# A change to a kernel

A Trainium2 kernel in raw Bass for eight cores. Each change is traced through the code before it is run; then its result is given, and at the end why.

## The inputs

From the reference program:

~~~python
kernel_name = 'mk_sandwich_d1_jaxref_1024_47e4a7'
def setup_inputs(seed: int = 0):
    np.random.seed(seed)
    _w = jnp.asarray
    def _L0_attn_setup():
        import jax, jax.numpy as jnp
        import numpy as np
        DIM = 1024
        HEADS = 16
        DIM_HEAD = 64
        B, S = (4, 2048)
        key = jax.random.key(seed)
        ks = jax.random.split(key, 6)
        sd = 1.0 / np.sqrt(DIM)
        return {'latents': jax.random.normal(ks[0], (B, S, DIM), dtype=jnp.float32), 'ln_gamma': jnp.ones((DIM,), dtype=jnp.float32), 'ln_beta': jnp.zeros((DIM,), dtype=jnp.float32), 'Wq': jax.random.normal(ks[1], (DIM, HEADS * DIM_HEAD), dtype=jnp.float32) * sd, 'Wk': jax.random.normal(ks[2], (DIM, HEADS * DIM_HEAD), dtype=jnp.float32) * sd, 'Wv': jax.random.normal(ks[3], (DIM, HEADS * DIM_HEAD), dtype=jnp.float32) * sd, 'Wo': jax.random.normal(ks[4], (HEADS * DIM_HEAD, DIM), dtype=jnp.float32) * sd}
    _L0_attn_in = _L0_attn_setup()
    def _L0_ffn_setup():
        import jax, jax.numpy as jnp
        import numpy as np
        DIM = 1024
        def _reference_tuple_inner(x, W_r, W_k, W_v, mu_r, mu_k):
            B, T, C = x.shape
            x_prev = jnp.concatenate([jnp.zeros((B, 1, C), x.dtype), x[:, :-1, :]], axis=1)
            xr = mu_r * x + (1.0 - mu_r) * x_prev
            xk = mu_k * x + (1.0 - mu_k) * x_prev
            r = jax.nn.sigmoid(jnp.einsum('btc,dc->btd', xr, W_r))
            k = jnp.einsum('btc,dc->btd', xk, W_k)
            k_act = jnp.square(jax.nn.relu(k))
            out = r * jnp.einsum('btc,dc->btd', k_act, W_v)
            new_state = x[:, -1, :]
            return (out, new_state)
        key = jax.random.key(seed)
        ks = jax.random.split(key, 6)
        B, T, C = (8, 2048, DIM)
        x = jax.random.normal(ks[0], (B, T, C), dtype=jnp.float32)
        s = 1.0 / np.sqrt(C)
        W_r = jax.random.uniform(ks[1], (C, C), jnp.float32, -s, s)
        W_k = jax.random.uniform(ks[2], (C, C), jnp.float32, -s, s)
        W_v = jax.random.uniform(ks[3], (C, C), jnp.float32, -s, s)
        mu_r = jax.random.uniform(ks[4], (C,), jnp.float32)
        mu_k = jax.random.uniform(ks[5], (C,), jnp.float32)
        return {'x': x, 'W_r': W_r, 'W_k': W_k, 'W_v': W_v, 'mu_r': mu_r, 'mu_k': mu_k}
    _L0_ffn_in = _L0_ffn_setup()
    _d = {
        "L0_attn_latents": _L0_attn_in["latents"],
        "L0_attn_ln_gamma": _L0_attn_in["ln_gamma"],
        "L0_attn_ln_beta": _L0_attn_in["ln_beta"],
        "L0_attn_Wq": _L0_attn_in["Wq"],
        "L0_attn_Wk": _L0_attn_in["Wk"],
        "L0_attn_Wv": _L0_attn_in["Wv"],
        "L0_attn_Wo": _L0_attn_in["Wo"],
        "L0_ffn_W_r": _L0_ffn_in["W_r"],
        "L0_ffn_W_k": _L0_ffn_in["W_k"],
        "L0_ffn_W_v": _L0_ffn_in["W_v"],
        "L0_ffn_mu_r": _L0_ffn_in["mu_r"],
        "L0_ffn_mu_k": _L0_ffn_in["mu_k"],
    }
    _x0 = _d["L0_attn_latents"]
    _d["L0_attn_latents"] = jax.random.normal(jax.random.fold_in(jax.random.key(seed), 1), (8, 4096, 1024), dtype=_x0.dtype)
    del _x0
    return _d
~~~

## The kernel

This version passes the check below. Parts that the changes do not touch are left out, as marked.

~~~python
import numpy as np
import concourse.bass as bass
import concourse.mybir as mybir
from concourse.bass_utils import run_bass_kernel_spmd
F32 = mybir.dt.float32
BF16 = mybir.dt.bfloat16
U8 = mybir.dt.uint8
AF = mybir.ActivationFunctionType
ALU = mybir.AluOpType
AX = mybir.AxisListType
EPS = 1e-5
S, D = 4096, 1024
CT = D // 128
NT = S // 128
NCH = S // 512
NP = 8
P1 = 3
P2 = NP - P1
NITEM = NP * 16
NB = NITEM * 8
NU = NITEM * 16
SC = 3
EB = 6
VLAG = 2
FB = 6
ATT_END = 8 * P1 * 16
def item_of(i):
    if i < P1 * 16:
        return i // 16, i % 16
    j = i - P1 * 16
    return P1 + (j % (2 * P2)) // 2, 2 * (j // (2 * P2)) + j % 2
TAIL_BANKS = 4
LAG_O = 13
# ... lines 34 to 112 left out
GROUPS, SLOTS = make_groups()
REAL = [x for x in GROUPS if x[0] is not None]
KIND_OF = [x[3:] for x in REAL]
G_OF = {x[3:]: x[0] for x in REAL}
TAIL = min(x[0] for x in REAL if x[1] is None)
ENDS = {}
# ... lines 119 to 121 left out
ENDS_AT = {x[3:]: x[2] for x in GROUPS if x[1] is not None}
LATE = [x for x in GROUPS if x[1] is None]
def bank_of(g):
    return 7 if g < TAIL else (g - TAIL) % TAIL_BANKS
EV_OF = []
# ... lines 127 to 131 left out
T_OF, T_KIND, T_COUNT = {}, [], []
# ... lines 133 to 137 left out
TH_AT = {}
# ... lines 139 to 188 left out
W_SEQ = []
# ... lines 190 to 205 left out
def norm_range(p):
    if p < P1:
        return 4 * p, 4 * p + 4
    return (4 * P1, 4 * P1 + 15) if p == P1 else (4 * P1 + 15, 4 * NP)
def bias_range(p):
    if p < P1:
        return p, 1
    return P1 + P2 * (p - P1), P2
def bias_of(i):
    pair, q = item_of(i)
    return pair if pair < P1 or q < 8 else pair + P2
FIN_ALL = ("fin", P1 + 1)
XS_END = [G_OF[("vb", ch, 3)] for ch in range(NCH)]
XS_END += [next(x[0] for x in REAL if x[3] == "kq" and x[4:7] == (NP - 1, ch, 1)) for ch in range(NCH)]
COST = {"sq": 0.45, "ksq": 0.45, "os": 1.1, "vs": 1.1, "B": 0.9, "C": 0.8, "C2": 1.4, "D": 0.9,
        "X": 1.05, "Y": 1.05, "Z": 0.3, "E": 0.9}
def pieces(grp):
    kind = grp[3]
    if kind == "kq":
        return [("sq", grp[7], grp[0])]
    out = []
    if kind == "k":
        out.append(("ksq", grp[4], grp[5]))
    for what in followups(grp):
        out.append(what)
        if what[0] == "C":
            out.append(("C2",) + what[1:])
    return out
DELAY = {"B": (("os", 1), 2), "C": (("B", None), 5), "C2": (("C", None), 0), "D": (("C2", None), 2),
         "E": (("vs", 1), 2)}
FIRST = {"os": "B", "C": "D", "vs": "E"}
def plan_pieces():
    plan, mixes, queue = [], [], []
    put = {}
    def may_go(what, b):
        kind, c, k = what[0:3]
        if kind in DELAY:
            (before, ec), delay = DELAY[kind]
            if put.get((before, c, k) if ec is None else (before, c, k, ec), NB * 2) + delay > b:
                return False
        i = 4 * c + k - 2
        return kind not in FIRST or i < 0 or (FIRST[kind], i // 4, i % 4) in put
    for b in range(NB + 8):
        step = (b - 9) % 8 if b >= 9 else 7
        room = 1.95 - (0.75, 1.1, 1.05, 1.05, 0.55, 0, 0, 0)[step]
        now = []
        for grp in ENDS.get(b, ()):
            if grp[0] is not None and EV_OF[grp[0]][0] == "d":
                room -= 0.75
            for what in pieces(grp):
                if what[0] in ("sq", "ksq"):
                    now.append(what)
                    room -= COST[what[0]]
                elif what[0] in ("X", "Y", "Z"):
                    mixes.append(what)
                else:
                    queue.append(what)
        for todo in (mixes, queue):
            skipped = set()
            for what in list(todo):
                if what[0] in skipped or room < 0.6 * COST[what[0]]:
                    skipped.add(what[0])
                elif what[0] in ("X", "Y", "Z") or may_go(what, b):
                    room -= COST[what[0]]
                    put[what] = b
                    todo.remove(what)
                    now.append(what)
                else:
                    skipped.add(what[0])
        plan.append(now)
    plan[-1] += mixes + queue
    return plan
PLAN = plan_pieces()
def build_nc():
    nc = bass.Bass("TRN2", target_bir_lowering=False)
    x_h = nc.dram_tensor("x", [S, D], F32, kind="ExternalInput").ap()
    w1_h = nc.dram_tensor("w1", [128, CT * 640], F32, kind="ExternalInput").ap()
    w2a_h = nc.dram_tensor("w2a", [128, CT * 512], F32, kind="ExternalInput").ap()
    w2b_h = nc.dram_tensor("w2b", [128, CT * 1920], F32, kind="ExternalInput").ap()
    wf_h = {n: nc.dram_tensor(n, [128, CT * D], F32, kind="ExternalInput").ap()
            for n in ("wo", "wr", "wk", "wv")}
    gam_h = nc.dram_tensor("gamma", [128, CT], F32, kind="ExternalInput").ap()
    bet_h = nc.dram_tensor("beta", [128, CT], F32, kind="ExternalInput").ap()
    mur_h = nc.dram_tensor("mur", [128, CT], F32, kind="ExternalInput").ap()
    muk_h = nc.dram_tensor("muk", [128, CT], F32, kind="ExternalInput").ap()
    out_h = nc.dram_tensor("out", [S, D], F32, kind="ExternalOutput").ap()
    xt_hbm = nc.dram_tensor("xt_h", [NCH * 128, CT * 512], BF16, kind="Internal").ap()
    qt_hbm = nc.dram_tensor("qt_h", [NP * 128, S], BF16, kind="Internal").ap()
    attn_hbm = nc.dram_tensor("attn_h", [D, S], BF16, kind="Internal").ap()
    xn_hbm = nc.dram_tensor("xn_h", [S, D], BF16, kind="Internal").ap()
    wf_hbm = {n: nc.dram_tensor(n + "_b", [128, CT * D], BF16, kind="Internal").ap()
              for n in ("wo", "wr", "wk", "wv")}
    def sem(name):
        return nc.alloc_semaphore(name)
    def sems(name, n):
        return [sem(f"{name}{i}") for i in range(n)]
    d_x = sems("d_x", 4)
    d_w1 = sem("d_w1")
    d_w2a = sem("d_w2a")
    d_w2b = sem("d_w2b")
    d_wc = sem("d_wc")
    d_wb = sem("d_wb")
    d_xt = sem("d_xt")
    d_xs = sems("d_xs", 2)
    d_qs = sems("d_qs", 3)
    d_q = sems("d_q", 3)
    d_at = sems("d_at", 2)
    d_at3 = sem("d_at3")
    d_wl = sems("d_wl", 2)
    d_acc = sems("d_acc", 4)
    d_x1w = sems("d_x1w", 4)
    d_xn = sems("d_xn", 2)
    d_tr = sems("d_tr", CT)
    d_out = sems("d_out", 4)
    s_const = sem("s_const")
    s_one = sem("s_one")
    s_id = sem("s_id")
    s_stat = sem("s_stat")
    s_rstd = sem("s_rstd")
# ... lines 325 to 343 left out
    s_fmm = sem("s_fmm")
    s_fev = sem("s_fev")
# ... lines 346 to 348 left out
    s_n3 = sem("s_n3")
# ... lines 350 to 354 left out
    s_mix = sem("s_mix")
    s_ksq = sem("s_ksq")
    s_a5 = sem("s_a5")
    s_r5 = sem("s_r5")
    s_n5 = sem("s_n5")
    fence = nc.alloc_sbuf_tensor("fence", [128, 212800], U8)
    base = 16512
    def at(name, cols, dtype, offset):
        return nc.alloc_sbuf_tensor_at(name, [128, cols], dtype, offset=base + offset)
    k1_sb = at("k1_sb", P1 * S, BF16, 0)
    v1_sb = at("v1_sb", NT * P1 * 128, BF16, 24576)
    k2_sb = at("k2_sb", P2 * S, BF16, 49152)
    v2_sb = at("v2_sb", NT * P2 * 128, BF16, 90112)
    w2b_sb = at("w2b_sb", CT * 1920, BF16, 131072)
    w2a_sb = at("w2a_sb", CT * 512, BF16, 161792)
    w1_sb = at("w1_sb", CT * 640, BF16, 169984)
    exp_sb = at("exp_sb", EB * 1024, BF16, 180224)
    xall_sb = at("xall_sb", NCH * CT * 512, BF16, 49152)
    x_sb = at("x_sb", 4 * D, F32, 114688)
    xa_sb = at("xa_sb", EB * D, BF16, 180224)
    xs_sb = [at("xs0_sb", CT * 512, BF16, 169984), at("xs1_sb", CT * 512, BF16, 161792)]
    at3_sb = at("at3_sb", CT * 512, BF16, 0)
    xr_sb = at("xr_sb", CT * 512, BF16, 8192)
    xk_sb = at("xk_sb", CT * 512, BF16, 16384)
    rt_sb = at("rt_sb", 4 * D, BF16, 24576)
    kact_sb = at("kact_sb", CT * 512, BF16, 32768)
    wf_sb = [at("wf0_sb", CT * D, BF16, 131072), at("wf1_sb", CT * D, BF16, 147456)]
    xnT_sb = at("xnT_sb", CT * 528, BF16, 163840)
    T_sb = [at(f"T{i}_sb", D, F32, o) for i, o in enumerate((172288, 40960, 45056, 192512 + 7168))]
    k1r_sb = at("k1r_sb", 2 * 512, BF16, 176384)
    o6 = 192512
    os_sb = at("os_sb", 512, F32, o6)
    rec_sb = at("rec_sb", 256, F32, o6 + 2048)
    attb_sb = at("attb_sb", 512, BF16, o6 + 3072)
    q_sb = at("q_sb", 3 * 512, BF16, o6 + 4096)
    qst_sb = at("qst_sb", 3 * 512, BF16, o6 + 7168)
    sq_sb = at("sq_sb", 4 * 512, BF16, o6 + 10240)
    xn_sb = [at("xn0_sb", D, BF16, o6 + 11264), at("xn1_sb", D, BF16, o6 + 14336)]
    tmp_sb = at("tmp_sb", 1024, BF16, o6 + 16384)
    ident_sb = at("ident_sb", 128, BF16, o6 + 18432)
    onesw = at("onesw", 32, BF16, o6 + 18688)
    ones_f = at("ones_f", 128, F32, o6 + 18752)
    qm_sb = at("qm_sb", 32, F32, o6 + 19264)
    rf_sb = at("rf_sb", 80, F32, o6 + 16384)
    gcol = at("gcol", CT, F32, o6 + 16704)
    bcol = at("bcol", CT, F32, o6 + 16736)
    const = at("const", 16, F32, o6 + 19392)
    msk_c, half_c, nhalf_c, ceps2_c = (const[:, 0:4], const[:, 4:9], const[:, 9:10], const[:, 10:11])
    km_sb = at("km_sb", 10, F32, o6 + 19456)
    prod_sb = at("prod_sb", 5, F32, o6 + 19520)
    root_sb = at("root_sb", 5, F32, o6 + 19552)
    bias_cols = at("bias_cols", P1 + 2 * P2, F32, o6 + 19968)
    mur_c = [at("mur_c", CT, F32, o6 + 19616), at("mur1_c", CT, F32, o6 + 19648)]
    muk_c = [at("muk_c", CT, F32, o6 + 19680), at("muk1_c", CT, F32, o6 + 19712)]
    st_sb = at("st_sb", 24, F32, o6 + 19744)
    mv_sb = at("mv_sb", 12, F32, o6 + 19840)
    ve_sb = at("ve_sb", 6, F32, o6 + 19904)
    rs_sb = at("rs_sb", 6, F32, o6 + 19936)
    st2_sb = at("st2_sb", 72, F32, 178432)
    ps = nc.alloc_psum_tensor("ps", [128, 4096], F32)
    ln = [{"st": [st2_sb[:, 36 * p + 12 * k:36 * p + 12 * k + 12] for k in range(3)],
           "mv": [mv_sb[:, 6 * p + 2 * k:6 * p + 2 * k + 2] for k in range(3)],
           "ve": [ve_sb[:, 3 * p + k:3 * p + k + 1] for k in range(3)],
           "rs": [rs_sb[:, 3 * p + k:3 * p + k + 1] for k in range(3)]} for p in range(2)]
    xnT3 = xnT_sb[:].rearrange("p (c t) -> p c t", t=528)
    def n_dma(i, k):
        return 16 * (i // k + 1)
    def bank(g, n=512):
        return ps[:, 512 * bank_of(g):512 * bank_of(g) + n]
    def x_chunk(ch, c, n0=0, n=512):
        o = (ch * CT + c) * 512 + n0
        return xall_sb[:, o:o + n]
    def k_at(p, c0, n):
        if p < P1:
            return k1_sb[:, p * S + c0:p * S + c0 + n]
        return k2_sb[:, (p - P1) * S + c0:(p - P1) * S + c0 + n]
    def v_at(p, kt, j):
        if p < P1:
            o = kt * P1 * 128 + p * 128 + 32 * j
            return v1_sb[:, o:o + 32]
        o = kt * P2 * 128 + (p - P1) * 128 + 32 * j
        return v2_sb[:, o:o + 32]
    def q_index(p, ch):
        return p * NCH + ch if p < P1 else P1 * NCH + P2 * ch + p - P1
    def m_of_q(n):
        if n < P1 * NCH:
            return 2 * n + 1
        return 2 * P1 * NCH + P2 * NCH + n - P1 * NCH
    def wait_emptied(e, g):
        who, n = EV_OF[g]
        e.wait_ge(s_fea if who == "a" else s_fev, n)
    def wait_t_free(e, n):
        if n >= 4:
            kind, c, t = T_KIND[n - 4]
            if kind == "o":
                e.wait_ge(s_xn, 4 * c + t + 1)
                e.wait_ge(d_x1w[n % 4], 16 * T_COUNT[n - 4])
            else:
                e.wait_ge(d_out[n % 4], 16 * T_COUNT[n - 4])
    def t_half(n, ec):
        return T_sb[n % 4][:, 512 * ec:512 * ec + 512]
    def qst_at(n):
        return qst_sb[:, (n % 3) * 512:(n % 3 + 1) * 512]
    def wait_qst_free(e, n):
        if n >= 3:
            e.wait_ge(d_qs[n % 3], n_dma(n - 3, 3))
            e.wait_ge(s_sq, m_of_q(n - 3) + 1)
    def run_sync(e):
        for i in range(NT):
            if i >= 4:
                e.wait_ge(s_xa, i - 3)
            e.dma_start(out=x_sb[:, (i % 4) * D:(i % 4 + 1) * D],
                        in_=x_h[i * 128:(i + 1) * 128, :]).then_inc(d_x[i % 4], 16)
        def q_load(n):
            p, q0 = item_of(2 * n)
            e.wait_ge(d_qs[n % 3], n_dma(n, 3))
            if n >= 3:
                e.wait_ge(s_sct, 32 * (n - 2))
            e.dma_start(out=q_sb[:, (n % 3) * 512:(n % 3 + 1) * 512],
                        in_=qt_hbm[p * 128:(p + 1) * 128, q0 * 256:q0 * 256 + 512]
                        ).then_inc(d_q[n % 3], 16)
        def attn_store(i):
            p, q = item_of(i)
            e.wait_ge(s_att, i + 1)
            e.dma_start(out=attn_hbm[p * 128:(p + 1) * 128, q * 256:(q + 1) * 256],
                        in_=attb_sb[:, (i % 2) * 256:(i % 2 + 1) * 256]).then_inc(d_at[i % 2], 16)
        def xs_load(n):
            if n == 0:
                e.wait_ge(s_pv, NT)
            elif n == 1:
                e.wait_ge(s_fmm, G_OF[("fin", P1 - 1)] + 1)
            else:
                e.wait_ge(s_fmm, XS_END[n - 2] + 1)
            e.wait_ge(d_xt, 16 * NCH)
            ch = n % NCH
            e.dma_start(out=xs_sb[n % 2][:], in_=xt_hbm[ch * 128:(ch + 1) * 128, :]
                        ).then_inc(d_xs[n % 2], 16)
        def at3_load(c):
            n = P1 * 16 + 2 * P2 * (c + 1)
            for s in range(2):
                e.wait_ge(d_at[s], 16 * n // 2)
            if c == 0:
                e.wait_ge(s_vs, ATT_END)
            else:
                e.wait_ge(s_fmm, G_OF[("o", c - 1, 3, 1)] + 1)
            e.dma_start(out=at3_sb[:].rearrange("p (c t) -> p c t", t=512),
                        in_=attn_hbm[:, c * 512:(c + 1) * 512].rearrange("(c p) t -> p c t", p=128)
                        ).then_inc(d_at3, 16)
        def weight_load(n):
            name, wc, buf, before = W_SEQ[n]
            if before is None:
                e.wait_ge(s_fmm, (XS_END[NCH - 1] if n == 0 else G_OF[FIN_ALL]) + 1)
                e.wait_ge(d_wb, 16 * 32)
            else:
                e.wait_ge(s_fmm, before + 1)
            for k in range(CT):
                e.dma_start(out=wf_sb[buf][:, k * D:(k + 1) * D],
                            in_=wf_hbm[name][:, k * D:(k + 1) * D]).then_inc(d_wl[buf], 16)
        def transposes(c):
            for s in range(2):
                e.wait_ge(d_xn[s], 32 * (c + 1))
            if c == 0:
                wait_emptied(e, G_OF[FIN_ALL])
            else:
                e.wait_ge(s_mix, c)
            for k in range(CT):
                e.dma_start_transpose(out=xnT_sb[:, k * 528 + 16:k * 528 + 528],
                                      in_=xn_hbm[c * 512:(c + 1) * 512, k * 128:(k + 1) * 128]
                                      ).then_inc(d_tr[k], 16)
# ... lines 524 to 528 left out
        for n, (_, _, _, before) in enumerate(W_SEQ):
# ... lines 530 to 554 left out
        rest = [n for n in range(len(W_SEQ)) if n in w_at.get(NB + 1, ())]
# ... lines 556 to 561 left out
        for s in range(4):
            e.wait_ge(d_out[s], 16 * max(T_COUNT[n] for n in range(s, len(T_KIND), 4) if T_KIND[n][0] == "v"))
    def run_scalar(e):
        e.wait_ge(s_const, 1)
        e.wait_ge(d_wc, 64)
        def rstd(i):
            e.wait_ge(s_stat, i + 1)
            sc = rs_sb[:, i % 4:i % 4 + 1]
            if i >= 4:
                e.wait_ge(s_xa, i - 3)
            e.activation(sc, mv_sb[:, 2 * (i % 4) + 1:2 * (i % 4) + 2], AF.Ln, scale=1.0 + EPS,
                         bias=ceps2_c)
            e.drain()
            e.activation(sc, sc, AF.Exp, scale=-0.5).then_inc(s_rstd, 1)
        def turned(ch, c):
            n = ch * CT + c
            e.wait_ge(s_tr, n + 1)
            e.activation(x_chunk(ch, c), ps[:, (n % 3) * 512:(n % 3 + 1) * 512], AF.Identity,
                         scale=gcol[:, c:c + 1], bias=bcol[:, c:c + 1]).then_inc(s_tev, 1)
        def key_or_query(ch, r):
            m = 2 * ch + r
            e.wait_ge(s_pq, m + 1)
            src = ps[:, (4 + r) * 512:(5 + r) * 512]
            if r == 0:
                dst = k_at(0, ch * 512, 512)
            else:
                wait_qst_free(e, ch)
                dst = qst_at(ch)
            e.activation(dst, src, AF.Copy).then_inc(s_pqe, 1)
        def value(ch, t):
            kt = 4 * ch + t
            e.wait_ge(s_pv, kt + 1)
            e.activation(v1_sb[:, kt * P1 * 128:(kt + 1) * P1 * 128],
                         ps[:, (6 + kt % 2) * 512:(6 + kt % 2) * 512 + P1 * 128],
                         AF.Copy).then_inc(s_pve, 1)
# ... lines 597 to 609 left out
        def gate(g, c, t, ec):
            if c >= 1:
                wait_emptied(e, G_OF[("v", c - 1, t, ec)])
            e.wait_ge(s_fmm, g + 1)
            e.activation(rt_sb[:, t * D + ec * 512:t * D + ec * 512 + 512], bank(g), AF.Tanh,
                         scale=0.5).then_inc(s_fea, 1)
        for u in range(NU):
# ... lines 617 to 620 left out
            elif u == 16 * (P1 * 16 + 4 * 2 * P2):
                e.wait_ge(s_bias, P1 + 2)
            if u % 2 == 0 and u >= EB:
                e.wait_ge(s_vs, (u - EB) // 2 + 1)
            e.wait_ge(s_sct, u + 1)
            k = bias_of(u // 16)
            e.activation(exp_sb[:, (u % EB) * 1024:(u % EB + 1) * 1024],
                         ps[:, (u % SC) * 1024:(u % SC + 1) * 1024], AF.Exp,
                         bias=bias_cols[:, k:k + 1], scale=0.125).then_inc(s_exp, 1)
        for u in range(NU, NU + 16):
            for g, _, _, _, c, t, ec in TH_AT.get(u, ()):
                gate(g, c, t, ec)
        for g, _, _, kind, c, *rest in LATE:
            if kind == "o":
                t, ec = rest
                n = T_OF[("o", c, t)]
                if ec == 0:
                    wait_t_free(e, n)
                e.wait_ge(s_fmm, g + 1)
                e.activation(t_half(n, ec), bank(g), AF.Copy).then_inc(s_fea, 1)
            elif kind == "r":
                gate(g, c, *rest)
            elif kind == "k":
                i = 8 * c + rest[0]
                e.wait_ge(s_ksq, i - 1)
                e.wait_ge(s_fmm, g + 1)
                e.activation(k1r_sb[:, (i % 2) * 512:(i % 2 + 1) * 512], bank(g),
                             AF.Relu).then_inc(s_fea, 1)
    def run_vector(e):
        e.memset(onesw[:], 1.0)
        e.memset(ones_f[:], 1.0)
        e.memset(half_c, 0.5)
        e.memset(nhalf_c, -0.5)
        e.memset(ceps2_c, EPS * EPS)
        e.memset(msk_c, 0.0)
        e.drain()
        for j in range(4):
            e.memset(const[32 * j:32 * j + 32, j:j + 1], 1.0 / 32.0)
        e.drain().then_inc(s_const, 1)
        def norm_column(n, count):
            e.wait_ge(s_pn, count)
            return e.reduce_max(qm_sb[:, n:n + 1], ps[:, 3 * 512:4 * 512], axis=AX.X)
        for i in range(NT + 1):
            if i < NT:
                e.wait_ge(d_x[i % 4], n_dma(i, 4))
                st = st_sb[:, 12 * (i % 2):12 * (i % 2) + 12]
                for half in range(2):
                    e.bn_stats(st[:, 6 * half:6 * half + 6],
                               x_sb[:, (i % 4) * D + half * 512:(i % 4) * D + half * 512 + 512])
                e.drain()
                e.bn_aggr(mv_sb[:, 2 * (i % 4):2 * (i % 4) + 2], st).then_inc(s_stat, 1)
            if i >= 1:
                k = i - 1
                if k >= EB:
                    e.wait_ge(s_tr, CT * ((k - EB) // 4 + 1))
                e.wait_ge(s_rstd, k + 1)
                e.tensor_scalar(xa_sb[:, (k % EB) * D:(k % EB + 1) * D],
                                x_sb[:, (k % 4) * D:(k % 4 + 1) * D],
                                mv_sb[:, 2 * (k % 4):2 * (k % 4) + 1], rs_sb[:, k % 4:k % 4 + 1],
                                ALU.subtract, ALU.mult).then_inc(s_xa, 1)
            if i in (17, 25):
                norm_column((i - 17) // 8, (i - 17) // 8 + 1).then_inc(s_pnr, 1)
        def fin_parts(p):
            n0, n1 = norm_range(p)
            e.drain()
            for j in range(4):
                op = e.tensor_scalar_mul(rf_sb[:, j:4 * (n1 - n0):4], qm_sb[:, n0:n1], msk_c[:, j:j + 1])
            op.then_inc(s_rf, 1)
        def fin_max(p, src):
            if p < P1:
                return e.reduce_max(km_sb[:, 0:2], src[:, 0:16].rearrange("p (c r) -> p r c", r=2), axis=AX.X)
            nk = P2 * NCH if p == P1 else 0
            if nk:
                e.reduce_max(km_sb[:, 0:P2], src[:, 0:nk].rearrange("p (c r) -> p r c", r=P2), axis=AX.X)
            return e.reduce_max(km_sb[:, P2:2 * P2],
                                src[:, nk:nk + 4 * P2].rearrange("p (c r) -> p r c", r=P2), axis=AX.X)
        def fin_bias(p):
            k, n = bias_range(p)
            e.drain()
            e.scalar_tensor_tensor(prod_sb[:, 0:n], km_sb[:, 0:n], 1.0 / 64.0,
                                   km_sb[:, n:2 * n], ALU.mult, ALU.mult).then_inc(s_prod, 1)
            e.wait_ge(s_root, p + 1)
            e.tensor_scalar_mul(bias_cols[:, k:k + n], root_sb[:, 0:n], -1.0).then_inc(s_bias, 1)
        norm_column(2, 3).then_inc(s_pnr, 1)
        norm_column(3, 4).then_inc(s_pnr, 1)
# ... lines 706 to 712 left out
        def emptied(grp):
# ... lines 714 to 716 left out
            if kind == "kq":
# ... lines 718 to 724 left out
                if m == 2 * P1 * NCH:
                    e.wait_ge(d_xt, 16 * NCH)
                e.wait_ge(s_fmm, g + 1)
                e.tensor_copy(dst, bank(g)).then_inc(s_fev, 1)
            elif kind in ("va", "vb"):
                ch, it = rest
                o = (4 * ch + it) * P2 * 128 + (512 if kind == "vb" else 0)
                n = P2 * 128 - 512 if kind == "vb" else 512
                e.wait_ge(s_fmm, g + 1)
                e.tensor_copy(v2_sb[:, o:o + n], bank(g, n)).then_inc(s_fev, 1)
            elif kind == "nrm":
                n = rest[0]
                e.wait_ge(s_fmm, g + 1)
                e.reduce_max(qm_sb[:, n:n + 1], bank(g), axis=AX.X).then_inc(s_fev, 1)
                for p in range(1, P1 + 2):
                    if norm_range(p)[1] == n + 1:
                        fin_parts(p)
            elif kind == "fin":
                e.wait_ge(s_fmm, g + 1)
                fin_max(rest[0], bank(g)).then_inc(s_fev, 1)
                fin_bias(rest[0])
                if rest[0] == P1 + 1:
                    e.memset(xnT3[:, :, 15:16], 0.0)
            elif kind == "k":
                c, f = rest
                i = 8 * c + f
                if i >= 2:
                    e.wait_ge(s_ksq, i - 1)
                e.wait_ge(s_fmm, g + 1)
                e.tensor_scalar_max(k1r_sb[:, (i % 2) * 512:(i % 2 + 1) * 512], bank(g),
                                    0.0).then_inc(s_fev, 1)
            else:
                c, t, ec = rest
                n = T_OF[(kind, c, t)]
                if ec == 0:
                    wait_t_free(e, n)
                if kind == "v":
                    wait_emptied(e, G_OF[("r", c, t, ec)])
                e.wait_ge(s_fmm, g + 1)
                if kind == "v":
                    e.scalar_tensor_tensor(t_half(n, ec), rt_sb[:, t * D + ec * 512:t * D + ec * 512 + 512],
                                           1.0, bank(g), ALU.add, ALU.mult).then_inc(s_fev, 1)
                else:
                    e.tensor_copy(t_half(n, ec), bank(g)).then_inc(s_fev, 1)
        def half_stats(n, ec, i, k, eps, signal):
            e.drain()
            d = ln[i % 2]
            e.bn_stats(d["st"][k][:, 6 * ec:6 * ec + 6], t_half(n, ec))
            if ec == 1:
                e.drain()
                e.bn_aggr(d["mv"][k], d["st"][k])
                e.drain()
                e.tensor_scalar_add(d["ve"][k], d["mv"][k][:, 1:2], eps).then_inc(signal, 1)
        def normed(dst, src, i, k):
            d = ln[i % 2]
            return e.tensor_scalar(dst, src, d["mv"][k][:, 0:1], d["rs"][k], ALU.subtract, ALU.mult)
        def mixed(dst, mu, c, k, signal):
            x = xnT3[:, k, 16:528]
            xp = xnT3[:, k, 15:527]
            tmp = tmp_sb[:, (k % 2) * 512:(k % 2 + 1) * 512]
            e.drain()
            e.tensor_scalar_mul(tmp, xp, mu[1][:, k:k + 1])
            e.drain()
            e.scalar_tensor_tensor(dst[:, k * 512:(k + 1) * 512], x, mu[0][:, k:k + 1], tmp,
                                   ALU.mult, ALU.add).then_inc(signal, 1)
        def behind(stage, c, k=0, *rest):
            i = 4 * c + k
            if stage == "sq":
                m, g = c, k
                p, ch, is_q = KIND_OF[g][1:4]
                src = qst_at(q_index(p, ch)) if is_q else k_at(p, ch * 512, 512)
                if m >= 2 * NCH + 4:
                    e.wait_ge(s_fmm, G_OF[("nrm", m // 4 - 1)] + 1)
                else:
                    e.wait_ge(s_pn, m // 4)
                wait_emptied(e, g)
                e.tensor_tensor(sq_sb[:, (m % 4) * 512:(m % 4 + 1) * 512], src, src,
                                ALU.mult).then_inc(s_sq, 1)
            elif stage == "ksq":
                f = k
                i = 8 * c + f
                k1 = k1r_sb[:, (i % 2) * 512:(i % 2 + 1) * 512]
                if c >= 1:
                    e.wait_ge(s_fmm, G_OF[("v", c - 1, 3, 1)] + 1)
                wait_emptied(e, G_OF[("k", c, f)])
                e.tensor_tensor(kact_sb[:, f * 512:(f + 1) * 512], k1, k1, ALU.mult).then_inc(s_ksq, 1)
            elif stage == "os":
                ec = rest[0]
                g = G_OF[("o", c, k, ec)]
                wait_emptied(e, g)
                half_stats(T_OF[("o", c, k)], ec, i, 0, EPS, s_a3)
            elif stage == "B":
                n = T_OF[("o", c, k)]
                e.wait_ge(s_r3, i + 1)
                normed(T_sb[n % 4][:], T_sb[n % 4][:], i, 0).then_inc(s_n3, 1)
            elif stage in ("C", "C2"):
                n = T_OF[("o", c, k)]
                x1 = T_sb[n % 4]
                d = ln[i % 2]
                half = 0 if stage == "C" else 1
                e.drain()
                e.wait_ge(d_acc[n % 4], 16 * T_COUNT[n])
                e.bn_stats(d["st"][1][:, 6 * half:6 * half + 6], x1[:, 512 * half:512 * half + 512])
                if half:
                    e.drain()
                    e.bn_aggr(d["mv"][1], d["st"][1])
                    e.drain()
                    e.tensor_scalar_add(d["ve"][1], d["mv"][1][:, 1:2], EPS).then_inc(s_a4, 1)
            elif stage == "D":
                x1 = T_sb[T_OF[("o", c, k)] % 4]
                if i >= 2:
                    e.wait_ge(d_xn[i % 2], n_dma(i - 2, 2))
                e.wait_ge(s_r4, i + 1)
                normed(xn_sb[i % 2][:], x1[:], i, 1).then_inc(s_xn, 1)
            elif stage == "X":
                e.wait_ge(d_tr[k], 16 * (c + 1))
                if c >= 1:
                    e.wait_ge(s_fmm, G_OF[("r", c - 1, 3, 1)] + 1)
                mixed(xr_sb, mur_c, c, k, s_xr)
            elif stage == "Y":
                if c >= 1:
                    e.wait_ge(s_fmm, G_OF[("k", c - 1, 7)] + 1)
                mixed(xk_sb, muk_c, c, k, s_xk)
            elif stage == "Z":
                e.drain()
                e.tensor_copy(xnT3[:, :, 15:16], xnT3[:, :, 527:528]).then_inc(s_mix, 1)
            elif stage == "vs":
                half_stats(T_OF[("v", c, k)], rest[0], i, 2, 4.0 * EPS, s_a5)
            else:
                n = T_OF[("v", c, k)]
                e.wait_ge(s_r5, i + 1)
                normed(T_sb[n % 4][:], T_sb[n % 4][:], i, 2).then_inc(s_n5, 1)
        def attention(i, step):
            if step == 0:
                e.wait_ge(s_vs, 8 * (i + 1))
                if i >= 1:
                    e.wait_ge(s_att, i)
                e.tensor_copy(os_sb[:], ps[:, 6 * 512:7 * 512]).then_inc(s_oev, 1)
            elif step == 1:
                e.drain()
                e.tensor_copy(rec_sb[0:64, :], os_sb[64:128, 256:512])
                e.tensor_copy(rec_sb[64:128, :], os_sb[0:64, 256:512])
                e.drain()
                e.tensor_tensor(rec_sb[:], rec_sb[:], os_sb[:, 256:512], ALU.add)
            elif step in (2, 3):
                e.drain()
                h = rec_sb[:, 128 * (step - 2):128 * (step - 1)]
                e.reciprocal(h, h)
            else:
                e.drain()
                if i >= 2:
                    e.wait_ge(d_at[i % 2], n_dma(i - 2, 2))
                e.tensor_tensor(attb_sb[:, (i % 2) * 256:(i % 2 + 1) * 256], os_sb[:, 0:256], rec_sb[:],
                                ALU.mult).then_inc(s_att, 1)
        for b in range(NB + 8):
            step = (b - 9) % 8
# ... lines 881 to 892 left out
    def run_tensor(e):
        e.wait_ge(s_const, 1)
        e.wait_ge(s_id, 1)
        def turn(ch, c):
            n = ch * CT + c
            e.wait_ge(s_xa, 4 * (ch + 1))
            if n >= 3:
                e.wait_ge(s_tev, n - 2)
            for t in range(4):
                xo = ((4 * ch + t) % EB) * D + c * 128
                mm = e.matmul(ps[:, (n % 3) * 512 + t * 128:(n % 3) * 512 + t * 128 + 128],
                              xa_sb[:, xo:xo + 128], ident_sb[:], start=True, stop=True)
            mm.then_inc(s_tr, 1)
        def key_or_query(ch, r):
            e.wait_ge(s_tev, CT * (ch + 1))
            e.wait_ge(d_w1, 32)
            if ch >= 1:
                e.wait_ge(s_pqe, 2 * ch + r - 1)
            for c in range(CT):
                mm = e.matmul(ps[:, (4 + r) * 512:(5 + r) * 512],
                              w1_sb[:, r * D + c * 128:r * D + c * 128 + 128], x_chunk(ch, c),
                              start=(c == 0), stop=(c == CT - 1))
            mm.then_inc(s_pq, 1)
        def value(ch, t):
            kt = 4 * ch + t
            if kt >= 2:
                e.wait_ge(s_pve, kt - 1)
            for c in range(CT):
                o = 2 * D + c * P1 * 128
                mm = e.matmul(ps[:, (6 + kt % 2) * 512:(6 + kt % 2) * 512 + P1 * 128],
                              x_chunk(ch, c, t * 128, 128), w1_sb[:, o:o + P1 * 128],
                              start=(c == 0), stop=(c == CT - 1))
            mm.then_inc(s_pv, 1)
        def norms(dst):
            for j in range(4):
                mm = e.matmul(dst[32 * j:32 * j + 32, :], onesw[:], sq_sb[:, j * 512:(j + 1) * 512],
                              start=True, stop=True, tile_position=(0, 32 * j))
            return mm
        def fin(dst, p):
            n0, n1 = norm_range(p)
            return e.matmul(dst[:, 0:4 * (n1 - n0)], ones_f[:], rf_sb[:, 0:4 * (n1 - n0)],
                            start=True, stop=True)
        def pre_norms(n):
            e.wait_ge(s_sq, 4 * n + 4)
            if n:
                e.wait_ge(s_pnr, n)
            norms(ps[:, 3 * 512:4 * 512]).then_inc(s_pn, 1)
# ... lines 940 to 954 left out
        def wait_ready(g):
# ... lines 956 to 963 left out
            if kind == "kq" or kind == "va":
# ... lines 965 to 968 left out
                if kind == "va":
                    e.wait_ge(d_xs[rest[0] % 2], n_dma(rest[0], 2))
                elif rest[0] >= P1:
                    n = rest[1] + NCH * rest[2]
                    e.wait_ge(d_xs[n % 2], n_dma(n, 2))
            elif kind == "nrm":
                e.wait_ge(s_sq, 4 * rest[0] + 4)
            elif kind == "fin":
                e.wait_ge(s_rf, rest[0] + 1)
            elif kind != "vb":
# ... lines 979 to 987 left out
                else:
                    e.wait_ge(s_ksq, CT * (c + 1))
        def operands(g, c, j):
            kind, *rest = KIND_OF[g]
# ... lines 992 to 1012 left out
        def filler(g, lo, hi):
# ... lines 1014 to 1016 left out
            if kind == "nrm":
                norms(bank(g)).then_inc(s_fmm, 1)
                return
            if kind == "fin":
                fin(bank(g), KIND_OF[g][1]).then_inc(s_fmm, 1)
                return
            for c in range(lo, hi):
# ... lines 1024 to 1027 left out
            if hi == CT:
                mm.then_inc(s_fmm, 1)
        def scores(u):
            i = u // 16
# ... lines 1032 to 1034 left out
            if u % 16 == 0:
                if i % 2 == 0:
                    e.wait_ge(d_q[i // 2 % 3], n_dma(i // 2, 3))
                if i == 0:
                    e.wait_ge(s_tev, CT * NCH)
                    e.wait_ge(s_pqe, 2 * NCH)
                elif i % 16 == 0 and i // 16 <= P1:
                    wait_emptied(e, G_OF[("fin", i // 16)])
            if u == 1:
                e.wait_ge(s_pnr, 5)
# ... lines 1045 to 1052 left out
        def values_and_sums(u):
# ... lines 1054 to 1056 left out
            if u == 0:
                e.wait_ge(s_pve, NT)
            elif u % 16 == 0:
                e.wait_ge(s_oev, i)
# ... lines 1061 to 1085 left out
    def run_gpsimd(e):
        e.dma_start(out=gcol[:], in_=gam_h).then_inc(d_wc, 16)
        e.dma_start(out=bcol[:], in_=bet_h).then_inc(d_wc, 16)
        e.dma_start(out=mur_c[0][:], in_=mur_h).then_inc(d_wc, 16)
        e.dma_start(out=muk_c[0][:], in_=muk_h).then_inc(d_wc, 16)
        e.dma_start(out=w1_sb[:, 0:2 * D], in_=w1_h[:, 0:2 * D]).then_inc(d_w1, 16)
        e.dma_start(out=w1_sb[:, 2 * D:], in_=w1_h[:, 2 * D:]).then_inc(d_w1, 16)
        e.memset(ident_sb[:], 1.0).then_inc(s_one, 1)
        e.wait_ge(s_one, 1)
        e.affine_select(ident_sb[:], ident_sb[:], [[-1, 128]], ALU.is_equal, 0.0, base=0,
                        channel_multiplier=1).then_inc(s_id, 1)
        def square(m, src):
            if m >= 4:
                e.wait_ge(s_pn, m // 4)
            e.tensor_tensor(sq_sb[:, (m % 4) * 512:(m % 4 + 1) * 512], src, src, ALU.mult).then_inc(s_sq, 1)
        def q_store(n, p, ch):
            e.dma_start(out=qt_hbm[p * 128:(p + 1) * 128, ch * 512:(ch + 1) * 512],
                        in_=qst_at(n)).then_inc(d_qs[n % 3], 16)
        def root(p):
            np_ = bias_range(p)[1]
            e.wait_ge(s_prod, p + 1)
            e.tensor_tensor(root_sb[:, 0:np_], prod_sb[:, 0:np_], half_c[:, 0:np_],
                            ALU.pow).then_inc(s_root, 1)
        e.wait_ge(s_const, 1)
        for m in range(2 * NCH):
            ch, r = m // 2, m % 2
            e.wait_ge(s_pqe, m + 1)
            if r == 0:
                square(m, k_at(0, ch * 512, 512))
            else:
                square(m, qst_at(ch))
                q_store(ch, 0, ch)
            if m == 2 * NCH - 5:
                e.dma_start(out=w2a_sb[:], in_=w2a_h).then_inc(d_w2a, 16)
        root(0)
        def behind(stage, c, k, *rest):
            i = 4 * c + k
            d = ln[i % 2]
            if stage == "os" and rest[0] == 1:
                e.wait_ge(s_a3, i + 1)
                e.tensor_tensor(d["rs"][0], d["ve"][0], nhalf_c, ALU.pow).then_inc(s_r3, 1)
            elif stage == "B":
                n = T_OF[("o", c, k)]
                e.wait_ge(s_n3, i + 1)
                e.dma_start(out=T_sb[n % 4][:], in_=x_h[i * 128:(i + 1) * 128, :], accum_op=ALU.add
                            ).then_inc(d_acc[n % 4], 16)
            elif stage == "C2":
                n = T_OF[("o", c, k)]
                e.wait_ge(s_a4, i + 1)
                e.tensor_tensor(d["rs"][1], d["ve"][1], nhalf_c, ALU.pow).then_inc(s_r4, 1)
                e.wait_ge(d_acc[n % 4], 16 * T_COUNT[n])
                e.dma_start(out=out_h[i * 128:(i + 1) * 128, :], in_=T_sb[n % 4][:]
                            ).then_inc(d_x1w[n % 4], 16)
            elif stage == "D":
                e.wait_ge(s_xn, i + 1)
                e.dma_start(out=xn_hbm[i * 128:(i + 1) * 128, :], in_=xn_sb[i % 2][:]
                            ).then_inc(d_xn[i % 2], 16)
            elif stage == "vs" and rest[0] == 1:
                e.wait_ge(s_a5, i + 1)
                e.tensor_tensor(d["rs"][2], d["ve"][2], nhalf_c, ALU.pow).then_inc(s_r5, 1)
            elif stage == "E":
                n, o = T_OF[("v", c, k)], T_OF[("o", c, k)]
                e.wait_ge(d_x1w[o % 4], 16 * T_COUNT[o])
                e.wait_ge(s_n5, i + 1)
                e.dma_start(out=out_h[i * 128:(i + 1) * 128, :], in_=T_sb[n % 4][:], accum_op=ALU.add
                            ).then_inc(d_out[n % 4], 16)
        def first_pass(grp):
            g, _, _, kind, *rest = grp
            if kind == "fin":
                root(rest[0])
            if kind != "kq":
                return
            p, ch, is_q, m = rest
            wait_emptied(e, g)
            if is_q:
                q_store(q_index(p, ch), p, ch)
            if m < 2 * NCH + 15:
                k = m - 2 * NCH
                e.dma_start(out=w2b_sb[:, k * D:(k + 1) * D],
                            in_=w2b_h[:, k * D:(k + 1) * D]).then_inc(d_w2b, 16)
# ... lines 1166 to 1210 left out
def kernel(**inputs):
    x, com = _prep_inputs(**inputs)
    B = x.shape[0]
    nc = build_nc()
    in_maps = [dict(com, x=np.ascontiguousarray(x[b])) for b in range(B)]
    res = run_bass_kernel_spmd(nc, in_maps, core_ids=list(range(B)))
    return np.stack([np.asarray(r["out"], dtype=np.float32) for r in res.results], axis=0)
~~~

## The check

Each version is built for the chip and then run in the instruction-level simulator with its race detector on. The run must end, and the outputs must be finite and agree with the reference within bounds. A version can fail by a data race, a semaphore race, a deadlock, NaN or inf, wrong values, a read of memory that it has not written, or a refusal by the build. The simulator fills memory that was never written with NaN and refuses most reads of bytes that still belong to an earlier tile.

## Change 1, to the kernel above

~~~diff
--- before.py
+++ after.py
@@ -217,8 +217,8 @@
 FIN_ALL = ("fin", P1 + 1)
 XS_END = [G_OF[("vb", ch, 3)] for ch in range(NCH)]
 XS_END += [next(x[0] for x in REAL if x[3] == "kq" and x[4:7] == (NP - 1, ch, 1)) for ch in range(NCH)]
-COST = {"sq": 0.45, "ksq": 0.45, "os": 1.1, "vs": 1.1, "B": 0.9, "C": 0.8, "C2": 1.4, "D": 0.9,
-        "X": 1.05, "Y": 1.05, "Z": 0.3, "E": 0.9}
+COST = {"sq": 0.45, "ksq": 0.45, "os": 1.1, "vs": 1.1, "B": 1.35, "C": 0.8, "C2": 1.4, "D": 0.9,
+        "X": 1.05, "Y": 1.05, "Z": 0.3, "E": 1.1}
 def pieces(grp):
     kind = grp[3]
     if kind == "kq":
@@ -231,7 +231,7 @@
         if what[0] == "C":
             out.append(("C2",) + what[1:])
     return out
-DELAY = {"B": (("os", 1), 2), "C": (("B", None), 5), "C2": (("C", None), 0), "D": (("C2", None), 2),
+DELAY = {"B": (("os", 1), 2), "C": (("B", None), 0), "C2": (("C", None), 0), "D": (("C2", None), 2),
          "E": (("vs", 1), 2)}
 FIRST = {"os": "B", "C": "D", "vs": "E"}
 def plan_pieces():
@@ -312,7 +312,7 @@
     d_at = sems("d_at", 2)
     d_at3 = sem("d_at3")
     d_wl = sems("d_wl", 2)
-    d_acc = sems("d_acc", 4)
+    d_xres = sem("d_xres")
     d_x1w = sems("d_x1w", 4)
     d_xn = sems("d_xn", 2)
     d_tr = sems("d_tr", CT)
@@ -368,10 +368,10 @@
     w2b_sb = at("w2b_sb", CT * 1920, BF16, 131072)
     w2a_sb = at("w2a_sb", CT * 512, BF16, 161792)
     w1_sb = at("w1_sb", CT * 640, BF16, 169984)
-    exp_sb = at("exp_sb", EB * 1024, BF16, 180224)
+    exp_sb = at("exp_sb", EB * 1024, BF16, 180480)
     xall_sb = at("xall_sb", NCH * CT * 512, BF16, 49152)
     x_sb = at("x_sb", 4 * D, F32, 114688)
-    xa_sb = at("xa_sb", EB * D, BF16, 180224)
+    xa_sb = at("xa_sb", EB * D, BF16, 180480)
     xs_sb = [at("xs0_sb", CT * 512, BF16, 169984), at("xs1_sb", CT * 512, BF16, 161792)]
     at3_sb = at("at3_sb", CT * 512, BF16, 0)
     xr_sb = at("xr_sb", CT * 512, BF16, 8192)
@@ -380,39 +380,40 @@
     kact_sb = at("kact_sb", CT * 512, BF16, 32768)
     wf_sb = [at("wf0_sb", CT * D, BF16, 131072), at("wf1_sb", CT * D, BF16, 147456)]
     xnT_sb = at("xnT_sb", CT * 528, BF16, 163840)
-    T_sb = [at(f"T{i}_sb", D, F32, o) for i, o in enumerate((172288, 40960, 45056, 192512 + 7168))]
-    k1r_sb = at("k1r_sb", 2 * 512, BF16, 176384)
-    o6 = 192512
+    T_sb = [at(f"T{i}_sb", D, F32, o) for i, o in enumerate((172288, 40960, 45056, 176384))]
+    o6 = 192768
     os_sb = at("os_sb", 512, F32, o6)
     rec_sb = at("rec_sb", 256, F32, o6 + 2048)
     attb_sb = at("attb_sb", 512, BF16, o6 + 3072)
     q_sb = at("q_sb", 3 * 512, BF16, o6 + 4096)
     qst_sb = at("qst_sb", 3 * 512, BF16, o6 + 7168)
     sq_sb = at("sq_sb", 4 * 512, BF16, o6 + 10240)
+    x3_sb = at("x3_sb", D, F32, o6 + 7168)
     xn_sb = [at("xn0_sb", D, BF16, o6 + 11264), at("xn1_sb", D, BF16, o6 + 14336)]
-    tmp_sb = at("tmp_sb", 1024, BF16, o6 + 16384)
-    ident_sb = at("ident_sb", 128, BF16, o6 + 18432)
-    onesw = at("onesw", 32, BF16, o6 + 18688)
-    ones_f = at("ones_f", 128, F32, o6 + 18752)
-    qm_sb = at("qm_sb", 32, F32, o6 + 19264)
+    tmp_sb = at("tmp_sb", 512, BF16, o6 + 16384)
     rf_sb = at("rf_sb", 80, F32, o6 + 16384)
     gcol = at("gcol", CT, F32, o6 + 16704)
     bcol = at("bcol", CT, F32, o6 + 16736)
-    const = at("const", 16, F32, o6 + 19392)
+    ident_sb = at("ident_sb", 128, BF16, o6 + 17408)
+    onesw = at("onesw", 32, BF16, o6 + 17664)
+    ones_f = at("ones_f", 128, F32, o6 + 17728)
+    qm_sb = at("qm_sb", 32, F32, o6 + 18240)
+    const = at("const", 16, F32, o6 + 18368)
     msk_c, half_c, nhalf_c, ceps2_c = (const[:, 0:4], const[:, 4:9], const[:, 9:10], const[:, 10:11])
-    km_sb = at("km_sb", 10, F32, o6 + 19456)
-    prod_sb = at("prod_sb", 5, F32, o6 + 19520)
-    root_sb = at("root_sb", 5, F32, o6 + 19552)
-    bias_cols = at("bias_cols", P1 + 2 * P2, F32, o6 + 19968)
-    mur_c = [at("mur_c", CT, F32, o6 + 19616), at("mur1_c", CT, F32, o6 + 19648)]
-    muk_c = [at("muk_c", CT, F32, o6 + 19680), at("muk1_c", CT, F32, o6 + 19712)]
-    st_sb = at("st_sb", 24, F32, o6 + 19744)
-    mv_sb = at("mv_sb", 12, F32, o6 + 19840)
-    ve_sb = at("ve_sb", 6, F32, o6 + 19904)
-    rs_sb = at("rs_sb", 6, F32, o6 + 19936)
-    st2_sb = at("st2_sb", 72, F32, 178432)
+    km_sb = at("km_sb", 10, F32, o6 + 18432)
+    prod_sb = at("prod_sb", 5, F32, o6 + 18496)
+    root_sb = at("root_sb", 5, F32, o6 + 18528)
+    bias_cols = at("bias_cols", P1 + 2 * P2, F32, o6 + 18560)
+    mur_c = [at("mur_c", CT, F32, o6 + 18624), at("mur1_c", CT, F32, o6 + 18656)]
+    muk_c = [at("muk_c", CT, F32, o6 + 18688), at("muk1_c", CT, F32, o6 + 18720)]
+    st_sb = at("st_sb", 72, F32, o6 + 18752)
+    mv_sb = at("mv_sb", 12, F32, o6 + 19040)
+    ve_sb = at("ve_sb", 6, F32, o6 + 19104)
+    rs_sb = at("rs_sb", 6, F32, o6 + 19136)
+    cc_sb = at("cc_sb", NT, F32, o6 + 19168)
+    nb_sb = at("nb_sb", 2, F32, o6 + 19296)
     ps = nc.alloc_psum_tensor("ps", [128, 4096], F32)
-    ln = [{"st": [st2_sb[:, 36 * p + 12 * k:36 * p + 12 * k + 12] for k in range(3)],
+    ln = [{"st": [st_sb[:, 36 * p + 12 * k:36 * p + 12 * k + 12] for k in range(3)],
            "mv": [mv_sb[:, 6 * p + 2 * k:6 * p + 2 * k + 2] for k in range(3)],
            "ve": [ve_sb[:, 3 * p + k:3 * p + k + 1] for k in range(3)],
            "rs": [rs_sb[:, 3 * p + k:3 * p + k + 1] for k in range(3)]} for p in range(2)]
@@ -641,10 +642,9 @@
             elif kind == "r":
                 gate(g, c, *rest)
             elif kind == "k":
-                i = 8 * c + rest[0]
-                e.wait_ge(s_ksq, i - 1)
-                e.wait_ge(s_fmm, g + 1)
-                e.activation(k1r_sb[:, (i % 2) * 512:(i % 2 + 1) * 512], bank(g),
+                f = rest[0]
+                e.wait_ge(s_fmm, max(g, G_OF[("v", c - 1, 3, 1)]) + 1)
+                e.activation(kact_sb[:, f * 512:(f + 1) * 512], bank(g),
                              AF.Relu).then_inc(s_fea, 1)
     def run_vector(e):
         e.memset(onesw[:], 1.0)
@@ -747,12 +747,10 @@
                     e.memset(xnT3[:, :, 15:16], 0.0)
             elif kind == "k":
                 c, f = rest
-                i = 8 * c + f
-                if i >= 2:
-                    e.wait_ge(s_ksq, i - 1)
+                if c >= 1:
+                    e.wait_ge(s_fmm, G_OF[("v", c - 1, 3, 1)] + 1)
                 e.wait_ge(s_fmm, g + 1)
-                e.tensor_scalar_max(k1r_sb[:, (i % 2) * 512:(i % 2 + 1) * 512], bank(g),
-                                    0.0).then_inc(s_fev, 1)
+                e.tensor_scalar_max(kact_sb[:, f * 512:(f + 1) * 512], bank(g), 0.0).then_inc(s_fev, 1)
             else:
                 c, t, ec = rest
                 n = T_OF[(kind, c, t)]
@@ -781,7 +779,7 @@
         def mixed(dst, mu, c, k, signal):
             x = xnT3[:, k, 16:528]
             xp = xnT3[:, k, 15:527]
-            tmp = tmp_sb[:, (k % 2) * 512:(k % 2 + 1) * 512]
+            tmp = tmp_sb[:]
             e.drain()
             e.tensor_scalar_mul(tmp, xp, mu[1][:, k:k + 1])
             e.drain()
@@ -801,29 +799,28 @@
                 e.tensor_tensor(sq_sb[:, (m % 4) * 512:(m % 4 + 1) * 512], src, src,
                                 ALU.mult).then_inc(s_sq, 1)
             elif stage == "ksq":
-                f = k
-                i = 8 * c + f
-                k1 = k1r_sb[:, (i % 2) * 512:(i % 2 + 1) * 512]
-                if c >= 1:
-                    e.wait_ge(s_fmm, G_OF[("v", c - 1, 3, 1)] + 1)
-                wait_emptied(e, G_OF[("k", c, f)])
-                e.tensor_tensor(kact_sb[:, f * 512:(f + 1) * 512], k1, k1, ALU.mult).then_inc(s_ksq, 1)
+                act = kact_sb[:, k * 512:(k + 1) * 512]
+                wait_emptied(e, G_OF[("k", c, k)])
+                e.tensor_tensor(act, act, act, ALU.mult).then_inc(s_ksq, 1)
             elif stage == "os":
                 ec = rest[0]
                 g = G_OF[("o", c, k, ec)]
                 wait_emptied(e, g)
                 half_stats(T_OF[("o", c, k)], ec, i, 0, EPS, s_a3)
             elif stage == "B":
-                n = T_OF[("o", c, k)]
+                t = T_sb[T_OF[("o", c, k)] % 4]
+                d = ln[i % 2]
                 e.wait_ge(s_r3, i + 1)
-                normed(T_sb[n % 4][:], T_sb[n % 4][:], i, 0).then_inc(s_n3, 1)
+                e.tensor_tensor(cc_sb[:, i:i + 1], d["mv"][0][:, 0:1], d["rs"][0], ALU.mult)
+                e.wait_ge(d_xres, 16 * (i + 1))
+                e.scalar_tensor_tensor(t[:], t[:], d["rs"][0], x3_sb[:], ALU.mult, ALU.add).then_inc(s_n3, 1)
             elif stage in ("C", "C2"):
                 n = T_OF[("o", c, k)]
                 x1 = T_sb[n % 4]
                 d = ln[i % 2]
                 half = 0 if stage == "C" else 1
                 e.drain()
-                e.wait_ge(d_acc[n % 4], 16 * T_COUNT[n])
+                e.wait_ge(s_n3, i + 1)
                 e.bn_stats(d["st"][1][:, 6 * half:6 * half + 6], x1[:, 512 * half:512 * half + 512])
                 if half:
                     e.drain()
@@ -851,9 +848,13 @@
             elif stage == "vs":
                 half_stats(T_OF[("v", c, k)], rest[0], i, 2, 4.0 * EPS, s_a5)
             else:
-                n = T_OF[("v", c, k)]
+                t = T_sb[T_OF[("v", c, k)] % 4]
+                d = ln[i % 2]
+                nb = nb_sb[:, i % 2:i % 2 + 1]
                 e.wait_ge(s_r5, i + 1)
-                normed(T_sb[n % 4][:], T_sb[n % 4][:], i, 2).then_inc(s_n5, 1)
+                e.scalar_tensor_tensor(nb, d["mv"][2][:, 0:1], d["rs"][2], cc_sb[:, i:i + 1], ALU.mult, ALU.add)
+                e.drain()
+                e.tensor_scalar(t[:], t[:], d["rs"][2], nb, ALU.mult, ALU.subtract).then_inc(s_n5, 1)
         def attention(i, step):
             if step == 0:
                 e.wait_ge(s_vs, 8 * (i + 1))
@@ -1118,6 +1119,8 @@
             if m == 2 * NCH - 5:
                 e.dma_start(out=w2a_sb[:], in_=w2a_h).then_inc(d_w2a, 16)
         root(0)
+        def x_load(i):
+            e.dma_start(out=x3_sb[:], in_=x_h[i * 128:(i + 1) * 128, :]).then_inc(d_xres, 16)
         def behind(stage, c, k, *rest):
             i = 4 * c + k
             d = ln[i % 2]
@@ -1125,15 +1128,13 @@
                 e.wait_ge(s_a3, i + 1)
                 e.tensor_tensor(d["rs"][0], d["ve"][0], nhalf_c, ALU.pow).then_inc(s_r3, 1)
             elif stage == "B":
-                n = T_OF[("o", c, k)]
-                e.wait_ge(s_n3, i + 1)
-                e.dma_start(out=T_sb[n % 4][:], in_=x_h[i * 128:(i + 1) * 128, :], accum_op=ALU.add
-                            ).then_inc(d_acc[n % 4], 16)
+                if i + 1 < NT:
+                    e.wait_ge(s_n3, i + 1)
+                    x_load(i + 1)
             elif stage == "C2":
                 n = T_OF[("o", c, k)]
                 e.wait_ge(s_a4, i + 1)
                 e.tensor_tensor(d["rs"][1], d["ve"][1], nhalf_c, ALU.pow).then_inc(s_r4, 1)
-                e.wait_ge(d_acc[n % 4], 16 * T_COUNT[n])
                 e.dma_start(out=out_h[i * 128:(i + 1) * 128, :], in_=T_sb[n % 4][:]
                             ).then_inc(d_x1w[n % 4], 16)
             elif stage == "D":
@@ -1153,6 +1154,11 @@
             g, _, _, kind, *rest = grp
             if kind == "fin":
                 root(rest[0])
+                if rest[0] == P1 + 1:
+                    wait_emptied(e, g)
+                    for s in range(3):
+                        e.wait_ge(d_qs[s], n_dma(P1 * NCH + P2 * NCH - 3 + s, 3))
+                    x_load(0)
             if kind != "kq":
                 return
             p, ch, is_q, m = rest
~~~

### Trace

1. The diff in order.
   - `COST` and `DELAY`: plan weights change, and "C" may now follow "B" with delay 0.
   - `d_acc` (4 semaphores) becomes a single `d_xres`.
   - `exp_sb` and `xa_sb` move up by 256 bytes. T3 moves to 176384, `k1r_sb` goes, and `o6` moves to 192768. `x3_sb` is new at o6+7168, and `tmp_sb` halves. The small columns move down, `st_sb` grows to 72, `st2_sb` goes, and `cc_sb` and `nb_sb` are new.
   - ScalarE and VectorE "k": relu goes straight into `kact_sb`. "ksq" squares in place.
   - `mixed`: one `tmp`.
   - "B": computes `cc`, then t*rs + x3. "C"/"C2" wait on `s_n3`. "E" subtracts `nb`.
   - GpSimd: `x_load` is added, "B" issues the next load, and "C2" loses its `d_acc` wait. `first_pass` at the last "fin" waits on `d_qs` and issues `x_load(0)`.

2. Plan. "C" at the same b as "B" is allowed because `put + 0 > b` is false. "B" is put first, and on VectorE "C" waits `s_n3 >= i+1`, an increment from an earlier instruction of that same queue. No cycle comes from this.

3. Space.
   - T3 covers 176384..180480, `exp_sb` 180480..192768, and o6 begins at 192768.
   - The last name, `nb_sb`, ends at o6+19304 = 212072. Adding 16512 gives 228584.
   - The fence of 212800 bytes covers offsets up to 212800, and the partition is 229376 bytes. It fits.
   - Among the small columns: `tmp_sb` 16384..17408, `ident_sb` 17408..17664, `onesw` ..17728, `ones_f` ..18240, `qm_sb` ..18368, `const` ..18432, `km_sb` ..18472, `prod_sb` 18496..18516, `root_sb` 18528..18548, `bias_cols` 18560..18612, `mur_c`/`muk_c` 18624..18752, `st_sb` ..19040, `mv_sb` ..19088, `ve_sb` 19104..19128, `rs_sb` 19136..19160, `cc_sb` 19168..19296. None overlap.
   - `tmp_sb` lies over `rf_sb`, `gcol` and `bcol`, as it did before, and `mixed` runs only in the second part.

4. T3 against `xs_sb[0]` (169984..178176). Can T3 be written while xs0 is still read? T0 at 172288 already lies in xs0 and is used by the earlier tile. T3 is first written for a later tile, after matmuls whose order is set by lines partly left out (`make_groups`). Nothing printed points to a failure.

5. `kact_sb` relu in place.
   - Writing `kact_sb` block f of chunk c must follow the "v" matmuls of c-1. VectorE waits `s_fmm >= G_OF[("v", c - 1, 3, 1)] + 1` for c >= 1, and ScalarE uses the max of that and g.
   - The removed `s_ksq` wait only guarded the two `k1r` slots.
   - "ksq" does `wait_emptied` on the relu, then squares elementwise over exactly the same bytes, so each value is read before it is replaced. The PE waits `s_ksq >= CT*(c+1)`. Closed.

6. Algebra of "B" and "E".
   - The old x1 was (t - m)*rs + x. The new one is t*rs + x, which exceeds it by cc = m*rs, constant along a row. Mean subtraction removes cc in the next norm.
   - `out_h` first receives x1 + cc, and "E" accumulates t*rs2 - (m2*rs2 + cc). The sum is the old value. `cc_sb[:, i:i+1]` has one column per tile, 32 in all, so no reuse occurs.

7. Same-engine reads after writes.
   - The Trainium skill states that VectorE's own pipeline flush does not make a same-engine read-after-write safe. `nb` is followed by `e.drain()` before its use.
   - `cc` is written in "B" and read in "E", with `half_stats`, which starts with a drain, in between.
   - t in "B" was written before the "os" drain. mv was drained before the increment that leads to `s_r3`.

8. `x3_sb` in the steady state. GpSimd at "B" waits `s_n3 >= i+1`, then loads tile i+1. VectorE at "B" for i waits `d_xres >= 16*(i+1)`. For i = 0 the wait is 16, for i = 15 it is 256, and for i = 31 it is 512. The last load is issued at i = 30. Only one load is in flight, so the count cannot be met by a partial later load.

9. "C2" store without `d_acc`. VectorE waited `s_n3 >= i+1` before the statistics that raise `s_a4`, so GpSimd's `s_a4` wait also orders the T write. Closed.

10. `x_load(0)`. `x3_sb` covers o6+7168..11264, which is all of `qst_sb` (7168..10240) plus the first slot of `sq_sb`. The sq readers, the norm matmuls, precede the last "fin" matmul, which `wait_emptied(e, g)` covers. The qst readers are the stores on `d_qs`, so the new waits need checking by number.
    - With P1 = 3, P2 = 5, NCH = 8, the argument is 24 + 40 - 3 + s = 61 + s.
    - s = 0: `d_qs[0] >= n_dma(61, 3)` = 16*(20+1) = 336.
    - s = 1: `d_qs[1] >= n_dma(62, 3)` = 16*21 = 336.
    - s = 2: `d_qs[2] >= n_dma(63, 3)` = 16*(21+1) = 352.

11. How far does each semaphore go? `q_store` increments `d_qs[n % 3]` by 16. n takes 0..7 in the first loop (`q_store(ch, 0, ch)`) and 8..63 through `q_index`.
    - `d_qs[0]`: n = 0, 3, ..., 63, which is 22 stores, 352.
    - `d_qs[1]`: n = 1, 4, ..., 61, which is 21 stores, 336.
    - `d_qs[2]`: n = 2, 5, ..., 62, which is 21 stores, 336.
    - Since 61 % 3 is 1, index s does not match 61 + s. The wait on `d_qs[2]` asks for 352, and only 336 can arrive.

12. Could another line raise `d_qs[2]`? The reader `q_load` agrees with the count: it waits `d_qs[n % 3] >= n_dma(n, 3)` for n up to 63, so the largest request there on `d_qs[2]` is 336 at n = 62. No printed line adds another increment. Parts of `run_gpsimd` are left out, but 64 query blocks leave no 65th store.

13. Is the block reached? `root(rest[0])` in `first_pass` is what raises `s_root` for p = P1+1, which VectorE's `fin_bias` waits for, so the branch must run. GpSimd then stops on `d_qs[2] >= 352`. Without it `d_xres` stays 0 and `s_r3` does not advance, so VectorE stops in the first "B", and the attention steps and PE behind it stop too.

14. Weighing. The off-by-residue wait also leaves `d_qs[0]` one store short (336 of 352), a possible race on qst slot 0, but the s = 2 wait comes right after and before the load is issued, so that load never starts. The hang is certain on every schedule. The forecast is a run that does not end.

Verdict before the run: it deadlocks (chance of passing: 3 in 100).

### Result

The version deadlocked.

~~~text
DeadlockException: Deadlock detected!
simulate(): machine quiescent with 5 timeline(s) still parked — deadlock:
  Core 0: PL is stuck at I-65975 (EventSemaphore, just before kernel.py:1123): d_qs2 (Sem114) is 336 and must be >= 352. Everything found on this core that adds to it has run; PL I-65967 (DMACopy, kernel.py:1103) is the last in program order.
  Core 0: ACT is stuck at I-3922 (EventSemaphore, just before kernel.py:628): s_sct (Sem161) is 976 and must be >= 977. PE I-37437 (Matmult, kernel.py:1050) would add 1, but comes 23 instructions after I-37414, where PE is stuck; 1071 more instructions would add to it.
  Core 0: DVE is stuck at I-8943 (EventSemaphore, just before kernel.py:814): s_r3 (Sem170) is 0 and must be >= 1. PL I-65978 (TensorTensor, kernel.py:1129) would add 1, but comes 3 instructions after I-65975, where PL is stuck; 31 more instructions would add to it.
  Core 0: PE is stuck at I-37414 (EventSemaphore, just before kernel.py:1027): s_fev (Sem167) is 211 and must be >= 212. DVE I-8948 (TensorCopy, kernel.py:766) would add 1, but comes 5 instructions after I-8943, where DVE is stuck; 164 more instructions would add to it.
  Core 0: SP is stuck at I-467 (EventSemaphore, just before kernel.py:480): s_att (Sem165) is 60 and must be >= 61. DVE I-9002 (TensorTensor, kernel.py:878) would add 1, but comes 59 instructions after I-8943, where DVE is stuck; 67 more instructions would add to it.
~~~

## Trying a fix

Steps 10 to 12 found this: PL is stuck on `d_qs2`, 336 of 352, because index s is paired with block 61 + s. The repair must derive semaphore and count from the same block number, which also raises the short `d_qs[0]` wait to 352.

~~~diff
--- before.py
+++ after.py
@@ -1157,6 +1157,6 @@
                 if rest[0] == P1 + 1:
                     wait_emptied(e, g)
-                    for s in range(3):
-                        e.wait_ge(d_qs[s], n_dma(P1 * NCH + P2 * NCH - 3 + s, 3))
+                    for n in range(P1 * NCH + P2 * NCH - 3, P1 * NCH + P2 * NCH):
+                        e.wait_ge(d_qs[n % 3], n_dma(n, 3))
                     x_load(0)
             if kind != "kq":
~~~

Blocks 61, 62 and 63 now ask `d_qs[1]` for 336, `d_qs[2]` for 336 and `d_qs[0]` for 352, exactly their totals, so `x_load(0)` follows every read of `qst_sb`. The open risks lie behind the hang: the new place of T3, and the relu waiting for the last "v" group, whose order is partly left out. Both look sound from the printed lines, so a pass is likely. Chance of passing: 84 in 100.

The patched version passed the check.

The run confirms that the three waits can be met and that the checker finds no race in T3's place or in the in-place relu; it was not run on a chip. The patch cures the fault and gives up nothing of the change. The forecast credits the `d_qs` waits with "every read of `qst_sb`"; they cover the stores, while `wait_emptied(e, g)` covers the squares. No other printed place has the slip.

## Why change 1 failed

A wait for a count above the sum of all increments is never met, and the code fixes that sum: `q_store` chooses its semaphore by `n % 3`, so the awaited index has to choose it the same way. Before the change the printed waits did so: `wait_qst_free` and `q_load` take semaphore and count from one n. A chip would hang too (not run), since each store adds 16 to its semaphore and no more stores exist.

The trace in hindsight. The forecast was right; steps 10 to 12 decided it.

Step 4 rested on left-out lines for T3 against `xs_sb[0]`. The deadlock left it untested; the patched version keeps that layout and passed, which settles it for the checker.

The second fault of step 14, `d_qs[0]` one store short, is real arithmetic. The patched version waits for all 22 stores there, and no run tested that fault alone.

Step 10 is incomplete where it says "The qst readers are the stores on `d_qs`". The squares of stage "sq" read `qst_at` too, which is why `wait_qst_free` also waits on `s_sq`. Their results feed the norm matmuls that precede the last "fin", so `wait_emptied(e, g)` covers them and the verdict does not change.

To carry over. When a new wait drains a ring of per-slot semaphores, compute for each slot the last index that lands on it and compare the awaited count with the sum of that slot's increments; a loop over slots need not line up with a run of indices.
